# A change to a kernel

A Trainium2 kernel in Tile for eight cores. Each change is traced through the code before it is run; then its result is given, and at the end why.

## The inputs

From the reference program:

~~~python
kernel_name = 'mk_seq_postln_d1_jaxref_r8_235fc1'
_drawn_inputs = setup_float32
def setup_float32(seed: int=0):
    np.random.seed(seed)
    _w = jnp.asarray
    def _L0_attn_setup():
        import jax, jax.numpy as jnp
        import numpy as np
        B, N, D, H = (4, 256, 128, 8)
        HD = D // H
        TEMPER = 1.0
        LN_EPS = 1e-05
        def _leaky(x):
            return jnp.where(x > 0, x, 0.01 * x)
        key = jax.random.key(0)
        ks = jax.random.split(key, 6)
        return {'h': jax.random.normal(ks[0], (B, N, D), dtype=jnp.float32), 'Wl': jax.random.normal(ks[1], (D, D), dtype=jnp.float32) * D ** (-0.5), 'Wr': jax.random.normal(ks[2], (D, D), dtype=jnp.float32) * D ** (-0.5), 'att_l': jax.random.normal(ks[3], (1, HD), dtype=jnp.float32) * HD ** (-0.5), 'att_r': jax.random.normal(ks[4], (1, HD), dtype=jnp.float32) * HD ** (-0.5), 'Wf': jax.random.normal(ks[5], (D, D), dtype=jnp.float32) * D ** (-0.5), 'ln_gamma': jnp.ones((D,), dtype=jnp.float32), 'ln_beta': jnp.zeros((D,), dtype=jnp.float32)}
    _L0_attn_in = _L0_attn_setup()
    def _L0_ffn_setup():
        import jax, jax.numpy as jnp
        import numpy as np
        D_MODEL = 128
        D_HIDDEN = 512
        NUM_BANKS = 16
        NUM_SELECTED = 2
        key = jax.random.key(0)
        ks = jax.random.split(key, 7)
        s = 0.02
        return {'tensor': jax.random.normal(ks[0], (4, 128, D_MODEL), dtype=jnp.float32), 'Wr': jax.random.normal(ks[1], (D_MODEL, NUM_BANKS), dtype=jnp.float32) * s, 'br': jnp.zeros((NUM_BANKS,), dtype=jnp.float32), 'W1': jax.random.normal(ks[2], (NUM_BANKS, D_MODEL, D_HIDDEN), dtype=jnp.float32) * s, 'b1': jnp.zeros((NUM_BANKS, D_HIDDEN), dtype=jnp.float32), 'W2': jax.random.normal(ks[3], (NUM_BANKS, D_HIDDEN, D_MODEL), dtype=jnp.float32) * s, 'b2': jnp.zeros((NUM_BANKS, D_MODEL), dtype=jnp.float32)}
    _L0_ffn_in = _L0_ffn_setup()
    _d = {'L0_attn_h': _L0_attn_in['h'], 'L0_attn_Wl': _L0_attn_in['Wl'], 'L0_attn_Wr': _L0_attn_in['Wr'], 'L0_attn_att_l': _L0_attn_in['att_l'], 'L0_attn_att_r': _L0_attn_in['att_r'], 'L0_attn_Wf': _L0_attn_in['Wf'], 'L0_attn_ln_gamma': _L0_attn_in['ln_gamma'], 'L0_attn_ln_beta': _L0_attn_in['ln_beta'], 'L0_ffn_Wr': _L0_ffn_in['Wr'], 'L0_ffn_br': _L0_ffn_in['br'], 'L0_ffn_W1': _L0_ffn_in['W1'], 'L0_ffn_b1': _L0_ffn_in['b1'], 'L0_ffn_W2': _L0_ffn_in['W2'], 'L0_ffn_b2': _L0_ffn_in['b2']}
    _x0 = _d['L0_attn_h']
    _d['L0_attn_h'] = jax.random.normal(jax.random.fold_in(jax.random.key(0), 1), (8, 256, 128), dtype=_x0.dtype)
    del _x0
    return _d
def setup_float32(seed=0):
    import zlib
    import numpy as np
    out = dict(_drawn_inputs(seed))
    spreads = {'L0_attn_ln_gamma': (1.0, 0.2),
     'L0_attn_ln_beta': (0.0, 0.1),
     'L0_ffn_br': (0.0, 0.619),
     'L0_ffn_b1': (0.0, 0.8),
     'L0_ffn_b2': (0.0, 0.625)}
    factors = {'L0_attn_Wl': 8.0,
     'L0_attn_att_l': 8.0,
     'L0_ffn_Wr': 3.81,
     'L0_ffn_W1': 7.143,
     'L0_ffn_W2': 5.526}
    for name, (base, spread) in spreads.items():
        noise = np.random.default_rng([zlib.crc32(name.encode()), seed]).standard_normal(out[name].shape)
        drawn = base * np.exp(spread * noise) if base else spread * noise
        out[name] = jnp.asarray(drawn.astype(out[name].dtype))
    for name, factor in factors.items():
        out[name] = (out[name] * factor).astype(out[name].dtype)
    return out
def setup_inputs():
    return {k: jnp.asarray(v).astype(jnp.bfloat16) for k, v in setup_float32(0).items()}
~~~

## The kernel

This version passes the check below.

~~~python
from contextlib import ExitStack
from concourse import bass, mybir
from concourse.libnrt import get_dma_mask_from_physical, physical_to_logical_core_id
F32 = mybir.dt.float32
BF16 = mybir.dt.bfloat16
ALU = mybir.AluOpType
ACT = mybir.ActivationFunctionType
AX = mybir.AxisListType
POOL = mybir.EngineType.Pool
PE = mybir.EngineType.PE
DVE = mybir.EngineType.DVE
ACTE = mybir.EngineType.Activation
NE = 16
EPS = 1e-5
DVE_BANKS = {1, 3, 5, 7, 9, 11, 14, 16, 19, 21, 23, 25, 27, 29}
def input_shard_spec():
    return {"L0_attn_h": (("core_a", "core_b", "hbm"), None, None)}
def bcast_rows(ap, n):
    return ap[:].unsqueeze(0).to_broadcast([n, ap.shape[-1]])
def kernel(tc, ins, outs):
    nc = tc.nc
    h = ins["L0_attn_h"]
    out = outs[0]
    with ExitStack() as es:
        sb = es.enter_context(tc.sbuf_pool(name="sb", bufs=1))
        wk = es.enter_context(tc.sbuf_pool(name="wk", bufs=3))
        ps = es.enter_context(tc.psum_pool(name="ps", bufs=1))
        es.enter_context(tc.manual_schedule(engines={PE, POOL, DVE, ACTE}))
        def hbank(shape, dtype, name):
            return ps.tile(shape, dtype, name=name, tag="h", bufs=5)
        def sbt(shape, dtype, name):
            return sb.tile(shape, dtype, name=name)
        gather = [sbt([64, 7, 256], BF16, f"gather{j}") for j in range(2)]
        ob = sbt([128, 2, 128], BF16, "ob")
        hx = sbt([128, 2, 128], BF16, "hx")
        wr = sbt([128, 128], BF16, "wr")
        wf = sbt([128, 128], BF16, "wf")
        attc = sbt([128, 1], BF16, "attc")
        gam = sbt([128, 128], BF16, "gam")
        bet = sbt([128, 128], BF16, "bet")
        b1n = sbt([16, 512], BF16, "b1n")
        b2n = sbt([16, 128], BF16, "b2n")
        brb = sbt([128, 16], BF16, "brb")
        wrt = sbt([128, 16], BF16, "wrt")
        w1 = [sbt([128, 2, 512], BF16, f"w1_{i}") for i in range(8)]
        w2 = [sbt([128, 2, 4, 128], BF16, f"w2_{i}") for i in range(8)]
        nc.sync.dma_start(out=hx[:], in_=h[0].rearrange("(j p) d -> p j d", j=2))
        nc.scalar.dma_start(out=wr[:], in_=ins["L0_attn_Wr"][:, :])
        nc.gpsimd.dma_start(
            out=attc[:],
            in_=ins["L0_attn_att_r"][0, :].unsqueeze(0).to_broadcast([8, 16]).unsqueeze(2),
        )
        nc.sync.dma_start(out=wf[:], in_=ins["L0_attn_Wf"][:, :])
        nc.sync.dma_start(out=b1n[:], in_=ins["L0_ffn_b1"][:, :])
        nc.sync.dma_start(out=bet[:], in_=bcast_rows(ins["L0_attn_ln_beta"], 128))
        nc.sync.dma_start(out=gam[:], in_=bcast_rows(ins["L0_attn_ln_gamma"], 128))
        nc.sync.dma_start(out=wrt[:], in_=ins["L0_ffn_Wr"][:, :])
        nc.sync.dma_start(out=brb[:], in_=bcast_rows(ins["L0_ffn_br"], 128))
        nc.sync.dma_start(out=b2n[:], in_=ins["L0_ffn_b2"][:, :])
        for i in range(8):
            e = 2 * i
            nc.sync.dma_start(
                out=w1[i][:], in_=ins["L0_ffn_W1"][e : e + 2].rearrange("e d n -> d e n")
            )
            nc.sync.dma_start(
                out=w2[i][:],
                in_=ins["L0_ffn_W2"][e : e + 2].rearrange("e (p c) m -> p e c m", c=4),
            )
        ones = sbt([128, 256], BF16, "ones")
        idb = sbt([128, 128], BF16, "idb")
        blk = sbt([128, 128], BF16, "blk")
        nc.vector.memset(ones[:], 1.0)
        nc.gpsimd.affine_select(
            out=idb[:], in_=ones[:, 0:128], compare_op=ALU.is_equal, fill=0.0, base=0,
            pattern=[[-1, 128]], channel_multiplier=1,
        )
        blk3 = blk[:].rearrange("p (a b) -> p a b", a=8)
        nc.gpsimd.affine_select(
            out=blk3, in_=ones[:, 0:128].rearrange("p (a b) -> p a b", a=8), compare_op=ALU.is_ge,
            fill=0.0, base=0, pattern=[[-16, 8], [0, 16]], channel_multiplier=1,
        )
        nc.gpsimd.affine_select(
            out=blk3, in_=blk3, compare_op=ALU.is_ge,
            fill=0.0, base=15, pattern=[[16, 8], [0, 16]], channel_multiplier=-1,
        )
        perm = sbt([128, 128], BF16, "perm")
        nc.gpsimd.affine_select(
            out=perm[:].rearrange("p (s q) -> p s q", s=2),
            in_=ones[:, 0:128].rearrange("p (s q) -> p s q", s=2), compare_op=ALU.is_equal,
            fill=0.0, base=0, pattern=[[-1, 2], [-2, 64]], channel_multiplier=1,
        )
        epst = sbt([128, 1], F32, "epst")
        nc.vector.memset(epst[:], EPS)
        for j in range(2):
            nc.vector.memset(gather[j][:], 0.0)
        nc.scalar.add_instruction(
            mybir.InstLoadActFuncSet(
                name=nc.get_next_instruction_name(), act_func_set_id=6, engine=ACTE
            )
        )
        cc = es.enter_context(
            tc.collective(replica_groups=[list(range(8))], shared_outs=[gather[0][:], gather[1][:]], sems=2)
        )
        recv = cc.sems
        junkp = ps.tile([128, 256], F32, name="junkp", tag="m", bufs=1)
        def busy(n):
            for _ in range(n):
                nc.tensor.matmul(junkp[:], lhsT=ones[:, 0:128], rhs=ones[:], start=True, stop=True)
        hT = sbt([128, 2, 128], BF16, "hT")
        hTv = hT[:].rearrange("p j n -> p (j n)")
        wrT = sbt([128, 128], BF16, "wrT")
        wfT = sbt([128, 128], BF16, "wfT")
        attB = sbt([128, 128], BF16, "attB")
        wa = sbt([128, 128], BF16, "wa")
        lkp = sbt([128, 256], BF16, "lkp")
        for j in range(2):
            tp = hbank([128, 128], BF16, "tp")
            nc.tensor.transpose(tp[:], hx[:, j, :], idb[:])
            nc.vector.tensor_copy(out=hT[:, j, :], in_=tp[:])
        tw = hbank([128, 128], BF16, "tw")
        nc.tensor.transpose(tw[:], wr[:], idb[:])
        nc.vector.tensor_copy(out=wrT[:], in_=tw[:])
        frT = ps.tile([128, 256], F32, name="frT", tag="y", bufs=2)
        nc.tensor.matmul(frT[:], lhsT=wrT[:], rhs=hTv, start=True, stop=True)
        nc.scalar.activation(out=lkp[:], in_=frT[:], func=ACT.Relu, scale=0.99)
        nc.vector.tensor_scalar(
            out=attB[:], in0=blk[:], scalar1=attc[:], scalar2=None, op0=ALU.mult
        )
        wap = hbank([128, 128], F32, "wap")
        nc.tensor.matmul(wap[:], lhsT=wr[:], rhs=attB[:], start=True, stop=True)
        nc.vector.tensor_scalar(out=wa[:], in0=wap[:], scalar1=0.01, scalar2=None, op0=ALU.mult)
        srR = hbank([128, 256], F32, "srR")
        nc.tensor.matmul(srR[:], lhsT=attB[:], rhs=lkp[:], start=True, stop=False)
        nc.tensor.matmul(srR[:], lhsT=wa[:], rhs=hTv, start=False, stop=True)
        tf = hbank([128, 128], BF16, "tf")
        nc.tensor.transpose(tf[:], wf[:], idb[:])
        nc.scalar.copy(out=wfT[:], in_=tf[:])
        nmx = sbt([128, 1], F32, "nmx")
        nc.vector.tensor_reduce(out=nmx[:], in_=srR[:], axis=AX.X, op=ALU.max, negate=True)
        hq = hbank([128, 2, 128], F32, "hq")
        for j in range(2):
            nc.tensor.matmul(hq[:, j, :], lhsT=perm[:], rhs=hx[:, j, :], start=True, stop=True)
        b1p = hbank([128, 4, 16], BF16, "b1p")
        b1v = b1n[:].rearrange("e (p c) -> e c p", c=4)
        for c in range(4):
            nc.tensor.transpose(b1p[:, c, :], b1v[:, c, :], idb[0:16, 0:16])
        b1T = sbt([128, 4, 16], F32, "b1T")
        b1h = sbt([128, 4, 16], BF16, "b1h")
        b1m = sbt([128, 4, 16], F32, "b1m")
        xb = sbt([128, 2, 128], F32, "xb")
        nc.vector.tensor_tensor(
            out=xb[:], in0=hq[:], in1=bet[:].unsqueeze(1).to_broadcast([128, 2, 128]), op=ALU.add
        )
        ex = sbt([128, 256], F32, "ex")
        ssum = sbt([128, 1], F32, "ssum")
        nc.scalar.activation(out=ex[:], in_=srR[:], func=ACT.Exp, bias=nmx[:], accum_out=ssum[:])
        nc.scalar.copy(out=b1T[:], in_=b1p[:])
        nc.gpsimd.tensor_scalar(out=b1m[:], in0=b1T[:], scalar1=-1.0, scalar2=None, op0=ALU.mult)
        nc.gpsimd.tensor_copy(out=b1h[:], in_=b1T[:])
        junk = sbt([128, 256], F32, "junk")
        ctxu = sbt([128, 1], F32, "ctxu")
        rsum = sbt([128, 1], F32, "rsum")
        nc.vector.scalar_tensor_tensor(
            out=junk[:], in0=ex[:], scalar=1.0, in1=frT[:], op0=ALU.mult, op1=ALU.mult,
            accum_out=ctxu[:],
        )
        nc.vector.reciprocal(out=rsum[:], in_=ssum[:])
        ctxb = sbt([128, 128], BF16, "ctxb")
        nc.vector.tensor_scalar(
            out=ctxb[:], in0=ones[:, 0:128], scalar1=ctxu[:], scalar2=rsum[:], op0=ALU.mult, op1=ALU.mult
        )
        ys = [
            hbank([128, 128], F32, "y0"),
            ps.tile([128, 128], F32, name="y1", tag="y", bufs=2),
        ]
        for j in range(2):
            nc.tensor.matmul(ys[j][:], lhsT=perm[:], rhs=hx[:, j, :], start=True, stop=False)
        busy(4)
        for j in range(2):
            nc.tensor.matmul(ys[j][:], lhsT=ctxb[:], rhs=wfT[:], start=False, stop=True)
        busy(14)
        st = sbt([128, 2, 6], F32, "st")
        mv = sbt([128, 2, 2], F32, "mv")
        rs = sbt([128, 2], F32, "rs")
        z1 = sbt([128, 2, 128], F32, "z1")
        st2 = sbt([128, 2, 6], F32, "st2")
        mv2 = sbt([128, 2, 2], F32, "mv2")
        rs2 = sbt([128, 2], F32, "rs2")
        x1 = sbt([128, 2, 128], F32, "x1")
        x1h = sbt([128, 2, 128], BF16, "x1h")
        x1l = sbt([128, 2, 128], BF16, "x1l")
        x1T = sbt([128, 2, 128], BF16, "x1T")
        x1lT = sbt([128, 2, 128], BF16, "x1lT")
        def rstd(dst, var):
            nc.scalar.activation(out=dst, in_=var, func=ACT.Ln, bias=epst[:])
            nc.scalar.activation(out=dst, in_=dst, func=ACT.Exp, scale=-0.5)
        def stats(mvj, stj, src):
            nc.vector.bn_stats(out=stj, in_=src)
            nc.vector.bn_aggr(out=mvj, in_=stj)
        def affine(j):
            nc.vector.scalar_tensor_tensor(
                out=z1[:, j, :], in0=z1[:, j, :], scalar=rs[:, j : j + 1], in1=xb[:, j, :],
                op0=ALU.mult, op1=ALU.add,
            )
        def norm(dst, j):
            nc.vector.tensor_scalar(
                out=dst, in0=z1[:, j, :], scalar1=mv2[:, j, 0:1], scalar2=rs2[:, j : j + 1],
                op0=ALU.subtract, op1=ALU.mult,
            )
        def center(j):
            nc.vector.scalar_tensor_tensor(
                out=z1[:, j, :], in0=ys[j][:], scalar=mv[:, j, 0:1], in1=gam[:],
                op0=ALU.subtract, op1=ALU.mult,
            )
        stats(mv[:, 0, :], st[:, 0, :], ys[0][:])
        rstd(rs[:, 0:1], mv[:, 0, 1:2])
        center(0)
        nc.vector.bn_stats(out=st[:, 1, :], in_=ys[1][:])
        affine(0)
        nc.vector.bn_aggr(out=mv[:, 1, :], in_=st[:, 1, :])
        rstd(rs[:, 1:2], mv[:, 1, 1:2])
        nc.vector.bn_stats(out=st2[:, 0, :], in_=z1[:, 0, :])
        center(1)
        nc.vector.bn_aggr(out=mv2[:, 0, :], in_=st2[:, 0, :])
        rstd(rs2[:, 0:1], mv2[:, 0, 1:2])
        affine(1)
        nc.vector.bn_stats(out=st2[:, 1, :], in_=z1[:, 1, :])
        norm(x1h[:, 0, :], 0)
        nc.vector.bn_aggr(out=mv2[:, 1, :], in_=st2[:, 1, :])
        xt0 = hbank([128, 128], BF16, "xt0")
        nc.tensor.transpose(xt0[:], x1h[:, 0, :], idb[:])
        nc.scalar.activation(out=rs2[:, 1:2], in_=mv2[:, 1, 1:2], func=ACT.Ln, bias=epst[:])
        nc.scalar.copy(out=x1T[:, 0, :], in_=xt0[:])
        nc.scalar.activation(out=rs2[:, 1:2], in_=rs2[:, 1:2], func=ACT.Exp, scale=-0.5)
        busy(3)
        norm(x1[:, 0, :], 0)
        nc.gpsimd.tensor_tensor(out=x1l[:, 0, :], in0=x1[:, 0, :], in1=x1h[:, 0, :], op=ALU.subtract)
        norm(x1h[:, 1, :], 1)
        x1Tv = x1T[:].rearrange("p j n -> p (j n)")
        hs = {}
        hbanks = {}
        def up(e):
            up_mm(e)
            up_relu(e)
        def up_mm(e):
            i, k = divmod(e, 2)
            wv = w1[i][:, k, :].rearrange("d (p c) -> d c p", c=4)
            hps = [hbank([128, 2, 256], F32, "hp") for _ in range(2)]
            if e == 0:
                for j in range(2):
                    if j:
                        xt1 = hbank([128, 128], BF16, "xt1")
                        nc.tensor.transpose(xt1[:], x1h[:, 1, :], idb[:])
                        nc.vector.tensor_copy(out=x1T[:, 1, :], in_=xt1[:])
                        norm(x1[:, 1, :], 1)
                        nc.gpsimd.tensor_tensor(
                            out=x1l[:, 1, :], in0=x1[:, 1, :], in1=x1h[:, 1, :], op=ALU.subtract
                        )
                    for c in range(4):
                        nc.tensor.matmul(
                            hps[c // 2][:, c % 2, j * 128 : (j + 1) * 128], lhsT=wv[:, c, :],
                            rhs=x1T[:, j, :], start=True, stop=True,
                        )
            else:
                for c in range(4):
                    nc.tensor.matmul(
                        hps[c // 2][:, c % 2, :], lhsT=wv[:, c, :], rhs=x1Tv, start=True, stop=True
                    )
            hbanks[e] = hps
        def up_relu(e):
            hT_e = wk.tile([128, 4, 256], BF16, name="he", tag="he", bufs=6)
            hps = hbanks[e]
            for q in range(2):
                cs = slice(2 * q, 2 * q + 2)
                if 2 * e + q in DVE_BANKS:
                    nc.vector.tensor_tensor(
                        out=hT_e[:, cs, :], in0=hps[q][:],
                        in1=b1m[:, cs, e].unsqueeze(2).to_broadcast([128, 2, 256]), op=ALU.max,
                    )
                else:
                    for r in range(2):
                        c = 2 * q + r
                        nc.scalar.activation(
                            out=hT_e[:, c, :], in_=hps[q][:, r, :], func=ACT.Relu,
                            bias=b1T[:, c, e : e + 1],
                        )
            hs[e] = hT_e
        yp = {}
        def down1(dst, e, j, first=True, last=True):
            i, k = divmod(e, 2)
            for c in range(4):
                nc.tensor.matmul(
                    dst, lhsT=hs[e][:, c, j * 128 : (j + 1) * 128], rhs=w2[i][:, k, c, :],
                    start=first and c == 0, stop=last and c == 3,
                )
        def down(e):
            i, k = divmod(e, 2)
            if k == 0:
                yp[i] = ps.tile([128, 2, 2, 128], F32, name="yp", tag="y", bufs=2)
            for j in range(2):
                down1(yp[i][:, k, j, :], e, j)
        up(0)
        g = sbt([128, 2, 16], F32, "g")
        gv = g[:].rearrange("p j e -> p e j")
        acc = sbt([128, 2, 2, 128], F32, "acc")
        base = sbt([128, 2, 128], F32, "base")
        def combine(i):
            gb = gv[:, 2 * i : 2 * i + 2, :].unsqueeze(3).to_broadcast([128, 2, 2, 128])
            dst = acc if i == 0 else wk.tile([128, 2, 2, 128], F32, name="ty", tag="ty", bufs=3)
            nc.vector.tensor_tensor(out=dst[:], in0=yp[i][:], in1=gb, op=ALU.mult)
            if i:
                nc.gpsimd.tensor_tensor(out=acc[:], in0=acc[:], in1=dst[:], op=ALU.add)
        def onto(j, src, e):
            nc.vector.scalar_tensor_tensor(
                out=base[:, j, :], in0=src, scalar=g[:, j, e : e + 1],
                in1=base[:, j, :], op0=ALU.mult, op1=ALU.add,
            )
        up_mm(1)
        xl = ps.tile([128, 2, 128], BF16, name="xl", tag="m", bufs=1)
        for j in range(2):
            nc.tensor.transpose(xl[:, j, :], x1l[:, j, :], idb[:])
        nc.vector.tensor_copy(out=x1lT[:], in_=xl[:])
        up_relu(1)
        up_mm(2)
        lg = ps.tile([128, 2, 16], F32, name="lg", tag="m", bufs=1)
        for j in range(2):
            nc.tensor.matmul(lg[:, j, :], lhsT=x1T[:, j, :], rhs=wrt[:], start=True, stop=False)
            nc.tensor.matmul(lg[:, j, :], lhsT=x1lT[:, j, :], rhs=wrt[:], start=False, stop=True)
        down(0)
        ls = sbt([128, 2, 16], F32, "ls")
        m8 = sbt([128, 2, 8], F32, "m8")
        nm = sbt([128, 2], F32, "nm")
        eg = sbt([128, 2, 16], F32, "eg")
        sg = sbt([128, 2], F32, "sg")
        gh = sbt([128, 2, 16], BF16, "gh")
        nc.vector.tensor_tensor(
            out=ls[:], in0=lg[:], in1=brb[:].unsqueeze(1).to_broadcast([128, 2, 16]), op=ALU.add
        )
        for j in range(2):
            nc.vector.max(out=m8[:, j, :], in_=ls[:, j, :])
        nc.vector.tensor_scalar(
            out=nm[:], in0=m8[:, :, 0], scalar1=-1.0, scalar2=None, op0=ALU.mult
        )
        up_relu(2)
        up_mm(3)
        for j in range(2):
            nc.scalar.activation(
                out=eg[:, j, :], in_=ls[:, j, :], func=ACT.Exp, bias=nm[:, j : j + 1],
                accum_out=sg[:, j : j + 1],
            )
        up_relu(3)
        down(1)
        up_mm(4)
        nc.vector.reciprocal(out=sg[:], in_=sg[:])
        for j in range(2):
            nc.vector.scalar_tensor_tensor(
                out=eg[:, j, :], in0=ls[:, j, :], scalar=m8[:, j, 1:2], in1=eg[:, j, :],
                op0=ALU.is_ge, op1=ALU.mult,
            )
        for j in range(2):
            nc.vector.tensor_scalar(
                out=g[:, j, :], in0=eg[:, j, :], scalar1=sg[:, j : j + 1], scalar2=None, op0=ALU.mult
            )
        nc.gpsimd.tensor_copy(out=gh[:], in_=g[:])
        up_relu(4)
        combine(0)
        down(2)
        up(5)
        down(3)
        combine(1)
        up(6)
        gTp = ps.tile([16, 2, 128], BF16, name="gTp", tag="m", bufs=1)
        gT = sbt([16, 2, 128], BF16, "gT")
        for j in range(2):
            nc.tensor.transpose(gTp[:, j, :], gh[:, j, :], idb[:])
        nc.scalar.copy(out=gT[:], in_=gTp[:])
        down(4)
        up(7)
        down(5)
        combine(2)
        up(8)
        cp = ps.tile([128, 16], F32, name="cp", tag="m", bufs=1)
        todo = [(b // 2, c) for b in sorted(DVE_BANKS) for c in (2 * (b % 2), 2 * (b % 2) + 1)]
        nc.tensor.matmul(cp[:], lhsT=b2n[:], rhs=idb[0:16, 0:16], start=True, stop=False)
        for n, (e, c) in enumerate(todo):
            nc.tensor.matmul(
                cp[:, e : e + 1], lhsT=w2[e // 2][:, e % 2, c, :], rhs=b1h[:, c, e : e + 1],
                start=False, stop=n == len(todo) - 1,
            )
        cb = sbt([128, 16], BF16, "cb")
        nc.vector.tensor_copy(out=cb[:], in_=cp[:])
        down(6)
        up(9)
        cT = ps.tile([16, 128], BF16, name="cT", tag="m", bufs=1)
        nc.tensor.transpose(cT[:], cb[:], idb[:])
        b2c = sbt([16, 128], BF16, "b2c")
        nc.vector.tensor_copy(out=b2c[:], in_=cT[:])
        down(7)
        combine(3)
        up(10)
        b2g = ps.tile([128, 2, 128], F32, name="b2g", tag="m", bufs=1)
        for j in range(2):
            nc.tensor.matmul(b2g[:, j, :], lhsT=gT[:, j, :], rhs=b2c[:], start=True, stop=True)
        nc.vector.tensor_tensor(out=base[:], in0=b2g[:], in1=x1[:], op=ALU.add)
        up(11)
        down(8)
        up(12)
        down(9)
        combine(4)
        nc.gpsimd.tensor_tensor(out=acc[:, 0], in0=acc[:, 0], in1=acc[:, 1], op=ALU.add)
        up(13)
        down(10)
        up(14)
        down(11)
        for k in range(2):
            for j in range(2):
                onto(j, yp[5][:, k, j, :], 10 + k)
        up(15)
        def down_onto(e):
            yt = hbank([128, 2, 128], F32, "yt")
            for j in range(2):
                down1(yt[:, j, :], e, j)
            for j in range(2):
                onto(j, yt[:, j, :], e)
        down_onto(12)
        nc.vector.tensor_tensor(out=base[:], in0=base[:], in1=acc[:, 0], op=ALU.add)
        down_onto(13)
        st3 = sbt([128, 2, 6], F32, "st3")
        mv3 = sbt([128, 2, 2], F32, "mv3")
        rs3 = sbt([128, 2], F32, "rs3")
        yt = {}
        for j in range(2):
            for e in (14, 15):
                if j == 0:
                    yt[e, j] = hbank([128, 128], F32, "yt")
                else:
                    yt[e, j] = ps.tile([128, 128], F32, name="yt", tag="y", bufs=2)
                down1(yt[e, j][:], e, j)
        def final(j):
            nc.vector.tensor_scalar(
                out=ob[:, j, :], in0=base[:, j, :], scalar1=mv3[:, j, 0:1], scalar2=rs3[:, j : j + 1],
                op0=ALU.subtract, op1=ALU.mult,
            )
        onto(0, yt[14, 0][:], 14)
        onto(1, yt[14, 1][:], 14)
        onto(0, yt[15, 0][:], 15)
        onto(1, yt[15, 1][:], 15)
        for j in range(2):
            stats(mv3[:, j, :], st3[:, j, :], base[:, j, :])
            rstd(rs3[:, j : j + 1], mv3[:, j, 1:2])
        final(0)
        final(1)
        def rank0_of(arm):
            node, phys = int(arm) // 128, int(arm) % 128
            chip = phys - phys % 8
            return next(k for k in range(chip, chip + 8) if physical_to_logical_core_id(k, node) % 8 == 0)
        for arm in tc.SwitchCoreId([POOL], n=512):
            r = arm.logical % 8
            if r == 0:
                total = 0
                node, phys = int(arm) // 128, int(arm) % 128
                chip = phys - phys % 8
                for k in range(chip, chip + 8):
                    if k != phys:
                        total += bin(get_dma_mask_from_physical(k, phys)).count("1")
                cc.wait_entry_barrier(synchronizes=[])
                for j in range(2):
                    cc.wait_inc(recv[j], 2 * total, acquire=[gather[j][:]])
            else:
                t = rank0_of(arm)
                for j in range(2):
                    for s in range(2):
                        cc.remote_dma(
                            gather[j][:, r - 1, 128 * s : 128 * s + 128],
                            ob[64 * s : 64 * s + 64, j, :],
                            remote_sem=recv[j], pid=t % 8, routing_id=arm.pa.rid,
                            dma_engine_mask=get_dma_mask_from_physical(int(arm) % 128, t),
                        )
        for j in range(2):
            rows = slice(128 * j, 128 * j + 128)
            nc.scalar.dma_start(
                out=out[0, rows, :].rearrange("(q s) d -> s q d", s=2), in_=ob[:, j, :]
            )
            nc.sync.dma_start(
                out=out[1:8, rows, :].rearrange("r (q s) d -> q r (s d)", s=2), in_=gather[j][:]
            )
~~~

## The check

Each version is built for the chip and then run in the instruction-level simulator with its race detector on. The run must end, and the outputs must be finite and agree with the reference within bounds. A version can fail by a data race, a semaphore race, a deadlock, NaN or inf, wrong values, a read of memory that it has not written, or a refusal by the build. The simulator fills memory that was never written with NaN and refuses most reads of bytes that still belong to an earlier tile. Tile gives a tile its slot at its first write; tiles of one tag take their slots in the order in which the code first writes them, while other ready work may be reordered; a deadlock over slots is found when the kernel is built.

## Change 1, to the kernel above

~~~diff
--- before.py
+++ after.py
@@ -117,21 +117,21 @@
             tp = hbank([128, 128], BF16, "tp")
             nc.tensor.transpose(tp[:], hx[:, j, :], idb[:])
             nc.vector.tensor_copy(out=hT[:, j, :], in_=tp[:])
+        attf = sbt([128, 1], F32, "attf")
+        nc.scalar.copy(out=attf[:], in_=attc[:])
+        nc.scalar.activation(out=attB[:], in_=blk[:], func=ACT.Copy, scale=attf[:])
         tw = hbank([128, 128], BF16, "tw")
         nc.tensor.transpose(tw[:], wr[:], idb[:])
         nc.vector.tensor_copy(out=wrT[:], in_=tw[:])
+        wap = hbank([128, 128], F32, "wap")
+        nc.tensor.matmul(wap[:], lhsT=wr[:], rhs=attB[:], start=True, stop=True)
+        nc.vector.tensor_scalar(out=wa[:], in0=wap[:], scalar1=0.01, scalar2=None, op0=ALU.mult)
         frT = ps.tile([128, 256], F32, name="frT", tag="y", bufs=2)
         nc.tensor.matmul(frT[:], lhsT=wrT[:], rhs=hTv, start=True, stop=True)
         nc.scalar.activation(out=lkp[:], in_=frT[:], func=ACT.Relu, scale=0.99)
-        nc.vector.tensor_scalar(
-            out=attB[:], in0=blk[:], scalar1=attc[:], scalar2=None, op0=ALU.mult
-        )
-        wap = hbank([128, 128], F32, "wap")
-        nc.tensor.matmul(wap[:], lhsT=wr[:], rhs=attB[:], start=True, stop=True)
-        nc.vector.tensor_scalar(out=wa[:], in0=wap[:], scalar1=0.01, scalar2=None, op0=ALU.mult)
         srR = hbank([128, 256], F32, "srR")
-        nc.tensor.matmul(srR[:], lhsT=attB[:], rhs=lkp[:], start=True, stop=False)
-        nc.tensor.matmul(srR[:], lhsT=wa[:], rhs=hTv, start=False, stop=True)
+        nc.tensor.matmul(srR[:], lhsT=wa[:], rhs=hTv, start=True, stop=False)
+        nc.tensor.matmul(srR[:], lhsT=attB[:], rhs=lkp[:], start=False, stop=True)
         tf = hbank([128, 128], BF16, "tf")
         nc.tensor.transpose(tf[:], wf[:], idb[:])
         nc.scalar.copy(out=wfT[:], in_=tf[:])
@@ -165,10 +165,8 @@
             accum_out=ctxu[:],
         )
         nc.vector.reciprocal(out=rsum[:], in_=ssum[:])
-        ctxb = sbt([128, 128], BF16, "ctxb")
-        nc.vector.tensor_scalar(
-            out=ctxb[:], in0=ones[:, 0:128], scalar1=ctxu[:], scalar2=rsum[:], op0=ALU.mult, op1=ALU.mult
-        )
+        ctx = sbt([128, 1], BF16, "ctx")
+        nc.vector.tensor_tensor(out=ctx[:], in0=ctxu[:], in1=rsum[:], op=ALU.mult)
         ys = [
             hbank([128, 128], F32, "y0"),
             ps.tile([128, 128], F32, name="y1", tag="y", bufs=2),
@@ -177,7 +175,7 @@
             nc.tensor.matmul(ys[j][:], lhsT=perm[:], rhs=hx[:, j, :], start=True, stop=False)
         busy(4)
         for j in range(2):
-            nc.tensor.matmul(ys[j][:], lhsT=ctxb[:], rhs=wfT[:], start=False, stop=True)
+            nc.tensor.matmul(ys[j][:], lhsT=ctx[:].to_broadcast([128, 128]), rhs=wfT[:], start=False, stop=True)
         busy(14)
         st = sbt([128, 2, 6], F32, "st")
         mv = sbt([128, 2, 2], F32, "mv")
@@ -214,28 +212,29 @@
             )
         stats(mv[:, 0, :], st[:, 0, :], ys[0][:])
         rstd(rs[:, 0:1], mv[:, 0, 1:2])
+        nc.vector.bn_stats(out=st[:, 1, :], in_=ys[1][:])
         center(0)
-        nc.vector.bn_stats(out=st[:, 1, :], in_=ys[1][:])
-        affine(0)
         nc.vector.bn_aggr(out=mv[:, 1, :], in_=st[:, 1, :])
         rstd(rs[:, 1:2], mv[:, 1, 1:2])
+        center(1)
+        affine(0)
         nc.vector.bn_stats(out=st2[:, 0, :], in_=z1[:, 0, :])
-        center(1)
+        affine(1)
         nc.vector.bn_aggr(out=mv2[:, 0, :], in_=st2[:, 0, :])
         rstd(rs2[:, 0:1], mv2[:, 0, 1:2])
-        affine(1)
         nc.vector.bn_stats(out=st2[:, 1, :], in_=z1[:, 1, :])
+        nc.vector.bn_aggr(out=mv2[:, 1, :], in_=st2[:, 1, :])
+        rstd(rs2[:, 1:2], mv2[:, 1, 1:2])
         norm(x1h[:, 0, :], 0)
-        nc.vector.bn_aggr(out=mv2[:, 1, :], in_=st2[:, 1, :])
-        xt0 = hbank([128, 128], BF16, "xt0")
-        nc.tensor.transpose(xt0[:], x1h[:, 0, :], idb[:])
-        nc.scalar.activation(out=rs2[:, 1:2], in_=mv2[:, 1, 1:2], func=ACT.Ln, bias=epst[:])
-        nc.scalar.copy(out=x1T[:, 0, :], in_=xt0[:])
-        nc.scalar.activation(out=rs2[:, 1:2], in_=rs2[:, 1:2], func=ACT.Exp, scale=-0.5)
+        norm(x1[:, 0, :], 0)
+        norm(x1h[:, 1, :], 1)
+        norm(x1[:, 1, :], 1)
+        xts = [hbank([128, 128], BF16, f"xt{j}") for j in range(2)]
+        nc.tensor.transpose(xts[0][:], x1h[:, 0, :], idb[:])
+        nc.scalar.copy(out=x1T[:, 0, :], in_=xts[0][:])
+        for j in range(2):
+            nc.gpsimd.tensor_tensor(out=x1l[:, j, :], in0=x1[:, j, :], in1=x1h[:, j, :], op=ALU.subtract)
         busy(3)
-        norm(x1[:, 0, :], 0)
-        nc.gpsimd.tensor_tensor(out=x1l[:, 0, :], in0=x1[:, 0, :], in1=x1h[:, 0, :], op=ALU.subtract)
-        norm(x1h[:, 1, :], 1)
         x1Tv = x1T[:].rearrange("p j n -> p (j n)")
         hs = {}
         hbanks = {}
@@ -246,26 +245,10 @@
             i, k = divmod(e, 2)
             wv = w1[i][:, k, :].rearrange("d (p c) -> d c p", c=4)
             hps = [hbank([128, 2, 256], F32, "hp") for _ in range(2)]
-            if e == 0:
-                for j in range(2):
-                    if j:
-                        xt1 = hbank([128, 128], BF16, "xt1")
-                        nc.tensor.transpose(xt1[:], x1h[:, 1, :], idb[:])
-                        nc.vector.tensor_copy(out=x1T[:, 1, :], in_=xt1[:])
-                        norm(x1[:, 1, :], 1)
-                        nc.gpsimd.tensor_tensor(
-                            out=x1l[:, 1, :], in0=x1[:, 1, :], in1=x1h[:, 1, :], op=ALU.subtract
-                        )
-                    for c in range(4):
-                        nc.tensor.matmul(
-                            hps[c // 2][:, c % 2, j * 128 : (j + 1) * 128], lhsT=wv[:, c, :],
-                            rhs=x1T[:, j, :], start=True, stop=True,
-                        )
-            else:
-                for c in range(4):
-                    nc.tensor.matmul(
-                        hps[c // 2][:, c % 2, :], lhsT=wv[:, c, :], rhs=x1Tv, start=True, stop=True
-                    )
+            for c in range(4):
+                nc.tensor.matmul(
+                    hps[c // 2][:, c % 2, :], lhsT=wv[:, c, :], rhs=x1Tv, start=True, stop=True
+                )
             hbanks[e] = hps
         def up_relu(e):
             hT_e = wk.tile([128, 4, 256], BF16, name="he", tag="he", bufs=6)
@@ -299,7 +282,20 @@
                 yp[i] = ps.tile([128, 2, 2, 128], F32, name="yp", tag="y", bufs=2)
             for j in range(2):
                 down1(yp[i][:, k, j, :], e, j)
-        up(0)
+        for e in range(2):
+            hbanks[e] = [hbank([128, 2, 256], F32, "hp") for _ in range(2)]
+        for j in range(2):
+            if j:
+                nc.tensor.transpose(xts[1][:], x1h[:, 1, :], idb[:])
+                nc.scalar.copy(out=x1T[:, 1, :], in_=xts[1][:])
+            for e in range(2):
+                wv = w1[0][:, e, :].rearrange("d (p c) -> d c p", c=4)
+                for c in range(4):
+                    nc.tensor.matmul(
+                        hbanks[e][c // 2][:, c % 2, j * 128 : (j + 1) * 128], lhsT=wv[:, c, :],
+                        rhs=x1T[:, j, :], start=True, stop=True,
+                    )
+        up_relu(0)
         g = sbt([128, 2, 16], F32, "g")
         gv = g[:].rearrange("p j e -> p e j")
         acc = sbt([128, 2, 2, 128], F32, "acc")
@@ -315,7 +311,6 @@
                 out=base[:, j, :], in0=src, scalar=g[:, j, e : e + 1],
                 in1=base[:, j, :], op0=ALU.mult, op1=ALU.add,
             )
-        up_mm(1)
         xl = ps.tile([128, 2, 128], BF16, name="xl", tag="m", bufs=1)
         for j in range(2):
             nc.tensor.transpose(xl[:, j, :], x1l[:, j, :], idb[:])
@@ -412,9 +407,16 @@
         down(10)
         up(14)
         down(11)
-        for k in range(2):
-            for j in range(2):
-                onto(j, yp[5][:, k, j, :], 10 + k)
+        ty5 = wk.tile([128, 2, 2, 128], F32, name="ty", tag="ty", bufs=3)
+        nc.vector.tensor_tensor(
+            out=ty5[:], in0=yp[5][:],
+            in1=gv[:, 10:12, :].unsqueeze(3).to_broadcast([128, 2, 2, 128]), op=ALU.mult,
+        )
+        for j in range(2):
+            for k in range(2):
+                nc.gpsimd.tensor_tensor(
+                    out=acc[:, 0, j, :], in0=acc[:, 0, j, :], in1=ty5[:, k, j, :], op=ALU.add
+                )
         up(15)
         def down_onto(e):
             yt = hbank([128, 2, 128], F32, "yt")
@@ -423,7 +425,6 @@
             for j in range(2):
                 onto(j, yt[:, j, :], e)
         down_onto(12)
-        nc.vector.tensor_tensor(out=base[:], in0=base[:], in1=acc[:, 0], op=ALU.add)
         down_onto(13)
         st3 = sbt([128, 2, 6], F32, "st3")
         mv3 = sbt([128, 2, 2], F32, "mv3")
@@ -441,7 +442,13 @@
                 out=ob[:, j, :], in0=base[:, j, :], scalar1=mv3[:, j, 0:1], scalar2=rs3[:, j : j + 1],
                 op0=ALU.subtract, op1=ALU.mult,
             )
+        def add_acc(j):
+            nc.vector.tensor_tensor(
+                out=base[:, j, :], in0=base[:, j, :], in1=acc[:, 0, j, :], op=ALU.add
+            )
         onto(0, yt[14, 0][:], 14)
+        add_acc(1)
+        add_acc(0)
         onto(1, yt[14, 1][:], 14)
         onto(0, yt[15, 0][:], 15)
         onto(1, yt[15, 1][:], 15)
~~~

### Trace

1. The diff, in order.
 - Front: new `attf` [128,1] F32. `attB` is now built on ScalarE by `ACT.Copy` with `scale=attf[:]`. `wap`/`wa` move ahead of `frT`, and the two `srR` matmuls swap, with their start/stop flags.
 - `ctxb` [128,128] becomes `ctx` [128,1] BF16, broadcast as `lhsT` of the `ys` matmuls.
 - Layer norm: the order of `bn_stats`, `center`, `affine`, `bn_aggr`, `norm` changes; `xts` are two tiles of tag `h`; the second `x1T` copy goes to ScalarE.
 - `up_mm` loses its `e == 0` branch. A block fills `hbanks[0]` and `hbanks[1]` (four `h` tiles), half by half. `up_mm(1)` goes.
 - Tail: banks 10 and 11 go through `ty5` (tag `ty`) and Pool adds into `acc[:, 0]`; `base += acc` moves into `add_acc(j)`, after the first `onto` of expert 14.

2. Is `attB` legal and the same value? `attc` is BF16 [128,1], written by the Pool-queue DMA. `nc.scalar.copy(out=attf[:], in_=attc[:])` writes all 128 rows as F32 before the activation reads them. The Trainium skill's ScalarE page gives `func(scale * in + bias)` with scale as a per-partition [128,1] pointer operand, and says that cheap functions such as copy sit in every table set, so set 6, loaded earlier, covers it. `blk` is 0/1, so the BF16 product equals the old DVE product. The operand is legal and the bytes are written first.

3. Does the front cycle between engines in program order? PE: `tp`, `tp`, `tw`, `wap` (needs `attB` from ScalarE), `frT` (needs `wrT` from DVE), `srR` with `wa`, `srR` with `lkp`. ScalarE: `attf`, `attB`, `lkp`. DVE: two `hT`, `wrT`, `wa`. `attB` needs `blk` and `attc`, both from Pool work that needs none of these results. `lkp` follows `frT`, and the last `srR` matmul follows `lkp`. No backward edge appears.

4. Is the `srR` group sound? The first matmul is now `wa`/`hTv` with `start=True, stop=False`; the second is `attB`/`lkp` with `start=False, stop=True`. Both cover the same [128,256] and nothing else starts in that bank between them. The sum is only reordered.

5. Is `ctx[:].to_broadcast([128, 128])` a usable stationary operand? `ctx` is written by `tensor_tensor(out=ctx[:], in0=ctxu[:], in1=rsum[:], op=ALU.mult)`, 128 partitions by one element, which is all that the read names: partition step one row, then step 0, count 128. The skill's TensorE page includes step 0 in the column step range for fast weight load (-1,023 to 1,024). Each of the 128 columns is `ctxu*rsum` rounded once to BF16, as `ctxb` held. This is a product, not an accumulation, so a low-precision accumulation check has nothing to object to.

6. Layer norm order, per half. Half 0: `stats`, `rstd`, `center(0)`, `affine(0)`, `bn_stats` into `st2[:, 0]`, `bn_aggr`, `rstd`, `norm`. Half 1: `bn_stats`, `bn_aggr` into `mv[:, 1]`, `rstd`, `center(1)`, `affine(1)`, `bn_stats` into `st2[:, 1]`, `bn_aggr`, `rstd`, two `norm`. Each reader comes after its writer in code, so Tile adds the waits. `x1[:, j]` and `x1h[:, j]` are both written before the Pool subtract into `x1l[:, j]`. No stale column remains.

7. Do five `h` slots suffice with four `hp` tiles and `xts[1]` alive? Counting first writes from slot 0: `tp` 0, `tp` 1, `tw` 2, `wap` 3, `srR` 4, `tf` 0, `hq` 1, `b1p` 2, `y0` 3, and `xt0` in a slot freed before it. Then `hp0a`, `hp0b`, `hp1a`, `hp1b` in the four other slots, written in the `j == 0` trip, and only then `xt1`, in the slot of `xt0`. The `tile()` call of `xt1` precedes the `hp` tiles, but the slot goes by first write. That slot's last user `xt0` is read by the ScalarE copy, issued earlier. `hp1b` needs `y0` gone: its last reader is `center(0)`, earlier on DVE. `hq` ends with `xb`, `b1p` with `b1T`, `tf` with `wfT`. Live at the peak: 4 + 1 = 5, exact but enough, also if slots come from any free one.

8. Can ScalarE block that peak? Its order is copy of `xt0`, copy of `xt1`, then `up_relu(0)`. The second copy waits for a PE transpose behind eight matmuls of half 0, which need only `x1T[:, 0]`, the loaded `w1[0]` and the slots of step 7. No wait depends on `up_relu(0)`. Next, `up_mm(2)` takes the slot of `xt1` and one freed by `up_relu(0)`; `up_mm(3)` takes the other one of these and one freed by `up_relu(1)`. The queues advance.

9. The two halves of one `hp` bank: j=0 writes columns 0:128, j=1 columns 128:256, each with `start=True, stop=True`. The later start clears bits, not data, by the skill's PSUM page, and no group is left open. Readers come with `up_relu`, after both halves, so PE and a reader do not meet in a bank. Indices: e=0,1 use `w1[0][:, e, :]`, i=0, k=e, right; `hbanks[1]` exists for `up_relu(1)`.

10. Tag `m`: `junkp` ends with `busy(3)`, before `xl`; `xl` is read into `x1lT` before `lg` is written. Tag `y`: `frT`, `y1`, then `yp`; `yt[14,1]` and `yt[15,1]` need `yp[4]` and `yp[5]` released, by `combine(4)` and the `ty5` multiply, both earlier on DVE. `yt[14,1]` and `yt[15,1]` then hold the two slots.

11. Tail arithmetic: `gv[:, 10:12, :]` broadcasts to [128,2,2,128] in order p, e, j, d, matching `yp[5][:, k, j, :]`. `acc[:, 0] += acc[:, 1]` stands after `combine(4)`, so Pool has folded before the four adds of `ty5[:, k, j, :]`; nothing goes to `acc[:, 1]` afterwards, so no term is lost. All Pool operands are SBUF; DVE has one PSUM input. `ty` has three slots, freed in Pool order.

12. Is `acc` counted once? The old add after `down_onto(12)` is removed; `add_acc(1)` and `add_acc(0)` each add one half. `base` also gets experts 14 and 15 in any order before `stats(mv3...)`. Experts 12 and 13 precede. The sum has each term once, with slightly different rounding.

13. SBUF shrinks: 256 bytes of `ctxb` give way to two one-column tiles. The exchange, its semaphores and `ob` are untouched.

14. Weighing: no certain or possible fault was found. The riskiest new access is `xts[1]` at the five-slot peak, closed by `nc.scalar.copy(out=x1T[:, 0, :], in_=xts[0][:])`, which frees its slot first. Some doubt stays with the step-0 stationary operand and the pointer scale on Copy. The forecast is a pass.

Verdict before the run: it passes the check (chance of passing: 88 in 100).

### Result

The version passed the check.

## Why change 1 passed

A near version read memory that it had not written, or went out of bounds:

~~~text
concourse.bass_interp.WorkerFailure: Worker process crashed during simulation: 1 (exit code 1), 2 (exit code 1), 3 (exit code 1), 4 (exit code 1), 5 (exit code 1), 6 (exit code 1), 7 (exit code 1), 8 (exit code 1)
Worker 1 raised RuntimeError: Attempt to read data for psum tensor xt1_297 (id: 14) accessed memory that's potentially conflicting with
- xt0_296 (line 30, id: 13)
(The other workers' errors are in this exception's `raised`, and on stderr.)
~~~

From that version to this one:

~~~diff
--- before.py
+++ after.py
@@ -233,5 +233,4 @@
         nc.tensor.transpose(xts[0][:], x1h[:, 0, :], idb[:])
         nc.scalar.copy(out=x1T[:, 0, :], in_=xts[0][:])
-        nc.scalar.copy(out=x1T[:, 1, :], in_=xts[1][:])
         for j in range(2):
             nc.gpsimd.tensor_tensor(out=x1l[:, j, :], in0=x1[:, j, :], in1=x1h[:, j, :], op=ALU.subtract)
@@ -289,4 +288,5 @@
             if j:
                 nc.tensor.transpose(xts[1][:], x1h[:, 1, :], idb[:])
+                nc.scalar.copy(out=x1T[:, 1, :], in_=xts[1][:])
             for e in range(2):
                 wv = w1[0][:, e, :].rearrange("d (p c) -> d c p", c=4)
~~~

The easiest place to break is tile `xts[1]` of tag `h`. The code makes both tiles in one line, `xts = [hbank([128, 128], BF16, f"xt{j}") for j in range(2)]`, but Tile gives a slot at the first write. Here the only write of `xts[1]`, `nc.tensor.transpose(xts[1][:], x1h[:, 1, :], idb[:])`, stands in the `if j:` branch, and its only read, `nc.scalar.copy(out=x1T[:, 1, :], in_=xts[1][:])`, comes directly after it. So the read depends on a write, and the tile takes its slot after `xts[0]` has been copied out. The four `hp` tiles and `xt1` are then exactly the five slots of tag `h`.

In the near version that copy stood right after the copy of `xts[0]`, ahead of the transpose. It read a tile that nothing had written yet. The diff shows that order, and the message shows the fault: the read of `xt1_297` touched memory "potentially conflicting with" `xt0_296`, a tile of the same tag. Likely the unwritten tile pointed at bytes that still belonged to `xt0`. The rule of slot at first write comes from the stated check; the failing read from the message. The changed lower hunk places the copy behind its transpose.

The trace in hindsight. The forecast was right. Steps 7 and 8 decided it: step 7 places `xt1`'s slot at its transpose, after the four `hp` tiles, and step 8 puts the copy of `xt1` behind that transpose. Recounted, the four `hp` tiles and `xt1` fill the five slots, as written. The result settles, for this check, the doubts kept in step 14, the step-0 stationary operand and the pointer scale on Copy; on a chip they are not run.

To carry over. When a change makes tiles in one place and writes them in another, check that every read of each tile stands after its own first write in the code, and count the tag's slots at that write.
